# Spectral-feature token embedding, rotary attention and routed mixture-of-experts layer

A Trainium2 kernel in raw Bass, and a series of changes to it. Each change is traced through the code, then its result is given.

The kernel runs three stages: `features` turns token frames into spectral features kept in `zcat`, `attention` embeds, normalises and attends over eight sequences, and `experts` routes each token to expert slots and mixes the results. Each stage gives each engine that it uses its own instruction stream, and explicit semaphores order the streams. In `attention` the tensor engine fills a ring of three PSUM banks counted by `ring_filled`, and the scalar and vector engines empty them and count on `ring_freed_act` and `ring_freed_dve`; a prologue prepares the first sequence and `body` then runs for the first, middle and last sequences. In `experts` one-hot tensors `place_hot` and `tile_hot`, double-buffered over eight groups, are multiplied to invert the slot assignment, after which tokens are gathered, sent through the experts, stored to `yslot` and mixed into the output.

## The inputs

The reference program's inputs, by name, type and shape:

~~~text
x: int32 [8, 1024]
L0_tok_emb_table: float32 [64, 179]
L0_tok_proj_w: float32 [77, 2112]
L0_tok_proj_b: float32 [77]
L0_tok_window: float32 [64]
L0_attn_Wq: float32 [256, 256]
L0_attn_bq: float32 [256]
L0_attn_Wk: float32 [256, 256]
L0_attn_bk: float32 [256]
L0_attn_Wv: float32 [256, 256]
L0_attn_bv: float32 [256]
L0_attn_Wo: float32 [256, 256]
L0_attn_bo: float32 [256]
L0_ffn_w_router: float32 [8, 256]
L0_ffn_w_gate: float32 [512, 256]
L0_ffn_w_down: float32 [8, 256, 512]
~~~

## The kernel

This version passes the check below. Parts that the changes do not touch are left out, as marked.

~~~python
import concourse.bass as bass
from concourse import mybir
from contextlib import ExitStack
F32 = mybir.dt.float32
BF16 = mybir.dt.bfloat16
I32 = mybir.dt.int32
U32 = mybir.dt.uint32
ALU = mybir.AluOpType
ACT = mybir.ActivationFunctionType
AX = mybir.AxisListType
B, T, V, D = 8, 1024, 64, 256
P = 128
NT = T // P
NFFT, NFRAME, NFREQ = 64, 17, 33
DEMB = 179
DST = D - DEMB
BF = B * NFRAME
NH, HD, HALF = 16, 16, 8
GH, NG = 4, 4
NE, HID, CAP = 8, 512, 1280
NTOK = B * T
NTILE = NTOK // P
NSLOT = NE * CAP
SCALE = HD ** -0.5
EPS = 1e-5
STACK = 6 * HD
VW = 32
# ... lines 28 to 30 left out
HEAD_TILES = [
# ... lines 32 to 37 left out
PV_ORDER = [
# ... lines 39 to 44 left out
NSTEP = len(HEAD_TILES)
STEPS = NG * NSTEP
TILES_OF_STEP = [4, 4, 4, 4, 2]
TILES_OF_GROUP = sum(TILES_OF_STEP)
# ... lines 49 to 61 left out
MAXB = max_banks()
MAX_FROM, MAX_TILES = 3, 13
# ... lines 64 to 67 left out
POST_USES = {(2, k): [("aT", k)] for k in range(4)} | {(3, k): [("wo", k)] for k in range(4)} \
    | {(11, k): [("x2T", k)] for k in range(4)} | {(12, 0): [("logit", 0)]}
QK_ORDER = (4, 5, 0, 1, 6, 7, 2, 3)
PRE_USES = {(1, k): [("emb", k)] for k in range(4)} | {(6, k): [("xT", k)] for k in range(4)} \
    | {(7 + k // 4, k % 4): [("qk", QK_ORDER[k])] for k in range(8)} \
    | {(9, k): [("v", 2 * k), ("v", 2 * k + 1)] for k in range(2)}
ROTARY = dict(zip([(s, k) for s in range(8, 14) for k in range(TILES_OF_STEP[s % NSTEP])],
                  [1, 1, 1, 1, 1, 2, 1, 1, 1, 0, 1, 1, 1, 1, 1, 1, 1, 1, 1, 1, 0, 0]))
STORES = {(10, 1): (1, 0), (11, 0): (0, 0), (13, 0): (0, 1), (14, 0): (1, 1)}
def extra_uses(s, k, pre, post):
    return (PRE_USES.get((s, k), []) if pre else []) + (POST_USES.get((s, k), []) if post else [])
# ... lines 79 to 84 left out
def max_turned(s, k, pre):
    g, t = divmod(s, NSTEP)
    return g + 1 if (t, k) == (NSTEP - 1, 1) and (g + 1 < NG or pre) else None
# ... lines 88 to 108 left out
SEGMENTS = {
# ... lines 110 to 117 left out
ACT_USES = ("emb", "xT", "qk", "aT", "x2T")
NB = 3
# ... lines 120 to 142 left out
def build(nc, ins, out):
# ... lines 144 to 146 left out
    with top:
        def dram(name, shape, dt):
            return nc.dram_tensor(name, shape, dt, kind="Internal").ap()
# ... lines 150 to 157 left out
        for name, shape, dt in (("zcat", [P, B, DST], F32), ("logits", [P, NTILE, NE], F32),
                                ("ident", [P, P], F32), ("b16", [P, 5, P], BF16),
                                ("iota", [P, V + 2 + NE + P], F32)):
            keep[name] = top.enter_context(nc.sbuf_tensor(name, shape, dt))
# ... lines 162 to 164 left out
def wait_for(eng, sem, value):
    if not isinstance(value, int) or value > 0:
        eng.wait_ge(sem, value)
def features(nc, scratch, keep, x_frames, pw, window, c_dft, c_ident, c_mask, c_iota):
    ctx = ExitStack()
    with ctx:
        def sb(name, shape, dt=F32):
            return ctx.enter_context(nc.sbuf_tensor(name, shape, dt))
        def sem(name):
            return ctx.enter_context(nc.semaphore(name))
        PER = 7
        groups = [(a, min(PER, BF - a)) for a in range(0, BF, PER)]
        W = 2 * NFREQ
# ... lines 178 to 191 left out
        bank = [ctx.enter_context(nc.psum_tensor(f"f_bank{i}", [P, 512], F32)) for i in range(2)]
        zbank = ctx.enter_context(nc.psum_tensor("zbank", [P, 512], F32))
        tbank = [ctx.enter_context(nc.psum_tensor(f"tbank{i}", [P, 512], F32)) for i in range(2)]
# ... lines 195 to 200 left out
        with nc.Block() as block:
            @block.sync
            def _(sp):
                for dst, src in ((xf_i[:], x_frames), (keep["iota"][:], c_iota), (win[:], window),
                                 (dft[:], c_dft), (keep["ident"][:], c_ident)):
                    sp.dma_start(dst, src).then_inc(loaded, 16)
                sp.dma_start(masks[:], c_mask).then_inc(consts_in, 16)
                sp.dma_start(pw_sb[:], pw).then_inc(consts_in, 16)
                sp.wait_ge(zero_set, 1)
                sp.dma_start(scratch["yslot"][NSLOT:NSLOT + P, :], zero[:]).then_inc(zero_out, 16)
                sp.wait_ge(zero_out, 16)
                sp.wait_ge(consts_in, 32)
            @block.vector
            def _(dve):
                nc.vector.memset(zero[:], 0.0).then_inc(zero_set, 1)
                dve.wait_ge(loaded, 80)
                nc.vector.tensor_copy(xf[:], xf_i[:]).then_inc(ids_float, 1)
                nc.vector.tensor_scalar(dftw[:], dft[:], win[:, 0:1], None, ALU.mult).then_inc(window_on, 1)
                dve.wait_ge(ids_float, 1)
                for n in range(len(groups) + 1):
                    if n < len(groups):
                        a, k = groups[n]
                        if n >= 2:
                            dve.wait_ge(spectrum_done, n - 1)
                        nc.vector.tensor_tensor(
                            onehot[:, n % 2, 0:k, :],
                            xf[:, a:a + k].unsqueeze(2).to_broadcast([NFFT, k, V]),
                            iota[0:NFFT].unsqueeze(1).to_broadcast([NFFT, k, V]),
                            ALU.is_equal).then_inc(onehot_made, 1)
                    if n >= 1:
                        a, k = groups[n - 1]
                        dve.wait_ge(squared, n)
                        nc.vector.tensor_tensor(power[:, a:a + k, :], square[:, (n - 1) % 2, 0:k, 0:NFREQ],
                                                square[:, (n - 1) % 2, 0:k, NFREQ:W], ALU.add).then_inc(powered, 1)
                dve.wait_ge(consts_in, 32)
                nc.vector.tensor_copy(keep["b16"][:], masks[:]).then_inc(masks_kept, 1)
                dve.wait_ge(z_done, 1)
                nc.vector.tensor_copy(zT[:], zbank[0:DST, 0:BF]).then_inc(z_copied, 1)
                for b in range(B):
                    dve.wait_ge(z_turned, b + 1)
                    nc.vector.tensor_copy(keep["zcat"][V:V + NFRAME, b, :],
                                          tbank[b % 2][0:NFRAME, 0:DST]).then_inc(z_kept, 1)
            @block.scalar
            def _(act):
                for n, (a, k) in enumerate(groups):
                    act.wait_ge(spectrum_done, n + 1)
                    if n >= 2:
                        act.wait_ge(powered, n - 1)
                    nc.scalar.activation(square[:, n % 2, 0:k, :],
                                         bank[n % 2][0:V, 0:k * W].rearrange("p (k w) -> p k w", w=W),
                                         ACT.Square).then_inc(squared, 1)
                act.wait_ge(powered, len(groups))
                nc.scalar.activation(mag[:], power[:], ACT.Sqrt).then_inc(mag_done, 1)
            @block.tensor
            def _(pe):
                pe.wait_ge(window_on, 1)
                for n, (a, k) in enumerate(groups):
                    pe.wait_ge(onehot_made, n + 1)
                    if n >= 2:
                        pe.wait_ge(squared, n - 1)
                    for i in range(k):
                        mm = nc.tensor.matmul(bank[n % 2][0:V, i * W:(i + 1) * W], onehot[:, n % 2, i, :],
                                              dftw[:], start=True, stop=True)
                    mm.then_inc(spectrum_done, 1)
                pe.wait_ge(mag_done, 1)
                pe.wait_ge(consts_in, 32)
                for f in range(NFREQ):
                    mm = nc.tensor.matmul(zbank[0:DST, 0:BF], pw_sb[:, f, :], mag[:, :, f],
                                          start=(f == 0), stop=(f == NFREQ - 1))
                mm.then_inc(z_done, 1)
                pe.wait_ge(z_copied, 1)
                for b in range(B):
                    if b >= 2:
                        pe.wait_ge(z_kept, b - 1)
                    nc.tensor.transpose(tbank[b % 2][0:NFRAME, 0:DST], zT[:, b * NFRAME:(b + 1) * NFRAME],
                                        keep["ident"][0:DST, 0:DST]).then_inc(z_turned, 1)
def attention(nc, scratch, keep, x_tok, emb, pb, wq, bq, wk, bk, wv, bv, wo, bo, wr, c_interp, c_rope):
    ctx = ExitStack()
    with ctx:
        def sb(name, shape, dt=F32):
            return ctx.enter_context(nc.sbuf_tensor(name, shape, dt))
        def sem(name):
            return ctx.enter_context(nc.semaphore(name))
        def psum(name, shape):
            return ctx.enter_context(nc.psum_tensor(name, shape, F32))
        ident = keep["ident"]
        identb, mask_q, mask_k = keep["b16"][:, 0, :], keep["b16"][:, 1, :], keep["b16"][:, 2, :]
        KE = V + NFRAME + 1
# ... lines 289 to 321 left out
        sums = sb("sums", [P, 2, 512])
        rec = sb("rec", [P, 4, GH, 1])
        attn = sb("attn", [P, NT, D])
        ring = [psum(f"ring{i}", [P, 512]) for i in range(NB)]
        st = [psum(f"st{i}", [P, T]) for i in range(2)]
        pv = psum("pv", [P, 512])
        emb_in = sem("emb_in")
        weights_in, ids_in, set_once, e_ready = sem("weights_in"), sem("ids_in"), sem("set_once"), sem("e_ready")
        ring_filled, ring_freed_act, ring_freed_dve = sem("ring_filled"), sem("ring_freed_act"), sem("ring_freed_dve")
        stats_done, aggr_done, rstd_done, normed = ([sem(f"{n}{i}") for i in range(2)] for n in
                                                    ("stats_done", "aggr_done", "rstd_done", "normed"))
        h_out, hp_in, hp_biased, h2_out, xn2_out = sem("h_out"), sem("hp_in"), sem("hp_biased"), sem("h2_out"), sem("xn2_out")
        rot_dve, rot_pool = sem("rot_dve"), sem("rot_pool")
# ... lines 335 to 341 left out
        ROT = 10
        LOADS = 6
        NTILES = NG * TILES_OF_GROUP
        N_W = 10
# ... lines 346 to 393 left out
        DVE_ROT, FIRST_ROT = [(0, 0), (1, 1)], [(0, 0), (0, 1), (1, 1)]
# ... lines 395 to 411 left out
        def _(sp):
# ... lines 413 to 417 left out
            def load_ids(rg, b):
                wait_for(sp, ring_filled, rg.start[0])
                sp.nop(nofuse=True)
                sp.dma_start(ids, x_tok[bass.ds(b, 1), :].to_broadcast([V, T])).then_inc(ids_in, 16)
            def store_h(rg, b):
                wait_freed(sp, rg, ("emb", 3))
                sp.nop(nofuse=True)
                sp.dma_start(rows_of("h", b), h[:]).then_inc(h_out, 16)
            def stacks(b, g):
# ... lines 427 to 432 left out
                for row, term, n in ((0, 0, 3), (3, 1, 2), (5, 2, 1)):
                    for i, buf in enumerate((qs, ks)):
# ... lines 435 to 437 left out
                        if i == 1:
                            src = src.to_broadcast([n, HD, GH, T])
                        sp.dma_start(buf[row * HD:(row + n) * HD, g % 2, :, :], src).then_inc(stack_in, 16)
            def shift_rows(rg, g):
                wait_freed(sp, rg, ("mT", g))
                sp.dma_start(qs[STACK:STACK + 2, g % 2, :, :], mT[:]).then_inc(m_rows, 16)
            def load_hp(b):
                wait_for(sp, h2_out, 16 * b)
# ... lines 446 to 453 left out
            def store_xn2(b):
                sp.wait_ge(normed[1], NT * (b + 1))
                sp.nop(nofuse=True)
                sp.dma_start(rows_of("xn2", b), xn[:]).then_inc(xn2_out, 16)
            def body(b, rg, pre, post):
                stacks(b, 1)
                if pre:
# ... lines 461 to 478 left out
            load_ids(rg, 0)
            sp.dma_start(e_lhs[V:KE, :], c_interp).then_inc(emb_in, 16)
            sp.wait_ge(set_once, 1)
            sp.dma_start(e_rhs[0:V, 0:DEMB], emb).then_inc(emb_in, 16)
            sp.dma_start(e_rhs[KE - 1:KE, DEMB:D], pb).then_inc(emb_in, 16)
            for dst, src in w_rows:
                sp.dma_start(dst, src).then_inc(weights_in, 16)
            store_h(rg, 0)
            for i, c in ((0, 0), (0, 1), (1, 0), (1, 1)):
# ... lines 488 to 498 left out
            sp.wait_ge(xn2_out, 16 * B)
            sp.wait_ge(h_out, 16 * B)
            sp.wait_ge(m_rows, 16 * NG * B)
            sp.wait_ge(stack_in, 16 * LOADS * NG * B)
        @block.gpsimd
        def _(pool):
            pool.wait_ge(weights_in, 16 * N_W)
            def copy_values(rg, b, g):
                if rg:
                    wait_freed(pool, rg, ("v", 3))
                wait_for(pool, pv_done, (b - 1) * STEPS + (g + 1) * NSTEP)
                pool.nop(nofuse=True)
                nc.gpsimd.tensor_copy(vals[:, :, g * GH:(g + 1) * GH, 0:HD],
                                      vnext[:, :, g * GH:(g + 1) * GH, :]).then_inc(vals_in, 1)
            def turn(rg, b, i, c):
                for n in range(ROT):
                    rotary(pool, nc.gpsimd, rg, b, i, c, 1, *turn_start(b, i, c), n)
            def add_bias(b):
                pool.wait_ge(hp_in, 16 * (b + 1))
                nc.gpsimd.tensor_tensor(hp[:], hp[:], bo_sb[:].unsqueeze(1).to_broadcast([P, NT, D]),
                                        ALU.add).then_inc(hp_biased, 1)
            def body(b, rg, pre, post):
                if post:
                    copy_values(None, b, 3)
                    add_bias(b - 1)
                if pre:
                    turn(rg, b + 1, 1, 0)
                    copy_values(rg, b + 1, 0)
                    turn(rg, b + 1, 0, 1)
                    for g in (1, 2):
                        copy_values(rg, b + 1, g)
            pool.wait_ge(set_once, 4)
            turn(Ring("pro"), 0, 1, 0)
            for g in range(NG):
                copy_values(Ring("pro"), 0, g)
            body(0, Ring("first"), True, False)
            with pool.Fori(1, B - 1) as b:
                body(b, Ring("mid", b), True, True)
            body(B - 1, Ring("last", B - 1), False, True)
            add_bias(B - 1)
        @block.scalar
        def _(act):
            def evac(rg, use, b):
                name, k = use
                src = filled(act, rg, use)[:]
                if name == "emb":
                    if k == 0:
                        wait_for(act, h_out, 16 * b)
                        wait_for(act, stats_done[0], NT * b)
                        wait_for(act, normed[0], NT * b)
                    nc.scalar.activation(h[:, 2 * k:2 * k + 2, :].rearrange("p t d -> p (t d)"), src,
                                         ACT.Copy).then_inc(ring_freed_act, 1)
                elif name == "qk":
                    i, c, half = k // 4, k // 2 % 2, k % 2
                    nc.scalar.activation(qk[:, i, half, c * 512:(c + 1) * 512], src, ACT.Identity,
                                         bias=qk_bias[:, i, half:half + 1]).then_inc(ring_freed_act, 1)
                else:
                    nc.scalar.activation(xnT[:, :, 256 * k:256 * (k + 1)], src.rearrange("p (c t) -> p c t", c=2),
                                         ACT.Copy).then_inc(ring_freed_act, 1)
            def exps(b, s, k, done):
                t = s % NSTEP
                act.wait_ge(st_done, b * NTILES + done + 1)
                if k == 0:
                    wait_for(act, pv_done, b * STEPS + s - 1)
                dst = probs[:, s % 2, k, :] if t < NSTEP - 1 else probs[:, s % 2, 2 * k:2 * k + 2, 0:512]
                src = st[done % 2][:] if t < NSTEP - 1 else st[done % 2][:].rearrange("p (h q) -> p h q", h=2)
                nc.scalar.activation(dst, src, ACT.Exp, scale=SCALE).then_inc(exp_done, 1)
            def copy_sums(b, g, half):
                if g < 0:
                    b, g = b - 1, NG - 1
                if half == 0:
                    act.wait_ge(pv_half, b * NG + g + 1)
                else:
                    act.wait_ge(pv_done, b * STEPS + (g + 1) * NSTEP)
                wait_for(act, rec_done, 2 * NG * b + 2 * g + half - 1)
                nc.scalar.activation(sums[:, half, :], pv[:], ACT.Copy).then_inc(pv_freed, 1)
            def body(b, rg, pre, post):
                done = 0
                for s in range(STEPS):
# ... lines 578 to 589 left out
            for name in ("emb", "xT"):
                for k in range(4):
                    evac(rg, (name, k), 0)
            act.wait_ge(weights_in, 16 * N_W)
            for k in QK_ORDER:
                evac(rg, ("qk", k), 0)
# ... lines 596 to 601 left out
            for name in ("aT", "x2T"):
                for k in range(4):
                    evac(rg, (name, k), B - 1)
        @block.vector
        def _(dve):
            nc.vector.memset(e_rhs[:], 0.0).then_inc(set_once, 1)
            nc.vector.memset(ks[STACK:STACK + 32, :, :, :], -1.0).then_inc(set_once, 1)
            nc.vector.memset(vals[:], 0.0).then_inc(set_once, 1)
            dve.wait_ge(set_once, 3)
            nc.vector.memset(vals[:, :, :, HD:HD + 1], 1.0).then_inc(set_once, 1)
            def norm_stats(rg, b, f, tiles):
                for t in tiles:
                    wait_freed(dve, rg, (("emb", "wo")[f], t // 2))
                    nc.vector.bn_stats(stats[:, f, t, :], (h, hp)[f][:, t, :]).then_inc(stats_done[f], 1)
            def deviation(b, f):
                dve.wait_ge(stats_done[f], NT * (b + 1))
# ... lines 618 to 623 left out
                def step(ins):
                    ins.then_inc(rstd_done[f], 1)
# ... lines 626 to 633 left out
                for r in range(3):
# ... lines 635 to 640 left out
                    y = rstd[:, f, r % 2]
            def normalise(rg, b, f, tiles):
                if tiles[0] == 0:
                    wait_for(dve, xn2_out, 16 * (b - 2 if f == 0 else b))
                    wait_for(dve, ring_filled, rg.filled(("xT", 3)) if f and ("xT", 3) in rg.at else rg.start[0])
                    dve.nop(nofuse=True)
                for t in tiles:
                    nc.vector.tensor_scalar(xn[:, t, :], (h, hp)[f][:, t, :], mv[:, f, t, 0:1], rstd[:, f, 0, t:t + 1],
                                            ALU.subtract, ALU.mult).then_inc(normed[f], 1)
            def embedding_operands(b):
                dve.wait_ge(ids_in, 16 * (b + 1))
                nc.vector.tensor_scalar(e_lhs[0:V, :], ids, iota_p[0:V], None, ALU.is_equal).then_inc(e_ready, 1)
                nc.vector.tensor_copy(e_rhs[V:V + NFRAME, DEMB:D],
                                      keep["zcat"][V:V + NFRAME, bass.ds(b, 1), :].rearrange("p b d -> p (b d)")
# ... lines 655 to 674 left out
            def scale_half(rg, b, g, half):
# ... lines 676 to 679 left out
                wait_for(dve, ring_freed_dve, rg.start[2] + counts(rg.uses[:n])[2])
                nc.vector.reciprocal(rec[:], src[:, :, :, HD:HD + 1]).then_inc(rec_done, 1)
                dve.wait_ge(rec_done, 2 * NG * b + 2 * g + half + 1)
                dst = attn[:, 4 * half:4 * half + 4, g * GH * HD:(g + 1) * GH * HD]
                nc.vector.tensor_tensor(dst.rearrange("p t (h v) -> p t h v", h=GH), src[:, :, :, 0:HD],
                                        rec[:].to_broadcast([P, 4, GH, HD]), ALU.mult).then_inc(ring_freed_dve, 1)
            def read(rg, use, b):
                name, k = use
                bank = filled(dve, rg, use)
                if name == "v":
                    if k == 0:
                        wait_for(dve, vals_in, NG * b)
                    nc.vector.tensor_tensor(vnext[:, 2 * k:2 * k + 2], bank[:].rearrange("p (t h v) -> p t h v", t=2, h=NH),
                                            bv_sb[:].rearrange("p (h v) -> p h v", h=NH).unsqueeze(1)
                                            .to_broadcast([P, 2, NH, HD]), ALU.add).then_inc(ring_freed_dve, 1)
                elif name == "wo":
                    if k == 0:
# ... lines 697 to 699 left out
                else:
                    nc.vector.tensor_copy(keep["logits"][:, bass.ds(b * NT, NT), :].rearrange("p t e -> p (t e)"),
                                          bank[:, 0:NT * NE]).then_inc(ring_freed_dve, 1)
            def between(rg, b, s, k, pre, post):
                if pre:
                    if (s, k) == (0, 3):
# ... lines 706 to 715 left out
                if post:
# ... lines 717 to 720 left out
                    if s == 10:
                        normalise(rg, b - 1, 1, (2 * k, 2 * k + 1))
            def body(b, rg, pre, post):
                for s in range(STEPS):
                    for k in range(TILES_OF_STEP[s % NSTEP]):
# ... lines 726 to 740 left out
            normalise(rg, 0, 0, range(NT))
            dve.wait_ge(weights_in, 16 * N_W)
            for n in range(ROT):
                dve_rotary(dve, rg, 0, 0, n)
# ... lines 745 to 759 left out
            norm_stats(rg, B - 1, 1, range(NT))
            deviation(B - 1, 1)
            normalise(rg, B - 1, 1, range(NT))
            read(rg, ("logit", 0), B - 1)
        @block.tensor
        def _(pe):
            pe.wait_ge(emb_in, 48)
            pe.wait_ge(set_once, 4)
            def turn_rows(bank, k, src):
                for c in range(2):
                    for u in range(2):
                        mm = nc.tensor.transpose(bank[:, (2 * c + u) * P:(2 * c + u + 1) * P],
                                                 src[:, 2 * k + u, c * P:(c + 1) * P], ident[:])
                return mm
            def rows_product(bank, k, w_sb):
# ... lines 775 to 779 left out
                return mm
            def extra(rg, use, b):
                name, k = use
                bank = take(pe, rg, use)
                if name == "emb":
                    if k == 0:
                        pe.wait_ge(e_ready, 2 * (b + 1))
                    for u in range(2):
                        t = 2 * k + u
                        mm = nc.tensor.matmul(bank[:, u * D:(u + 1) * D], e_lhs[:, t * P:(t + 1) * P], e_rhs[:],
                                              start=True, stop=True)
                elif name in ("xT", "x2T"):
                    pe.wait_ge(normed[0 if name == "xT" else 1], NT * b + 2 * k + 2)
                    mm = turn_rows(bank, k, xn)
                elif name == "aT":
                    if k == 0:
                        wait_freed(pe, rg, ("turn", -1, 1))
                    mm = turn_rows(bank, k, attn)
                elif name == "qk":
                    i, c, half = k // 4, k // 2 % 2, k % 2
                    if k == QK_ORDER[0]:
                        wait_freed(pe, rg, ("xT", 3))
                    for ch in range(2):
                        mm = nc.tensor.matmul(bank[:], (wq_sb, wk_sb)[i][:, ch, half * P:(half + 1) * P],
                                              xnT[:, ch, c * 512:(c + 1) * 512], start=(ch == 0), stop=(ch == 1))
                elif name == "v":
                    mm = rows_product(bank, k, wv_sb)
                elif name == "wo":
                    wait_freed(pe, rg, ("aT", k))
                    mm = rows_product(bank, k, wo_sb)
                else:
                    wait_freed(pe, rg, ("x2T", 3))
                    for t in range(NT):
                        for c in range(2):
                            mm = nc.tensor.matmul(bank[:, t * NE:(t + 1) * NE], xnT[:, c, t * P:(t + 1) * P],
                                                  wr_sb[:, c, :], start=(c == 0), stop=(c == 1))
                mm.then_inc(ring_filled, 1)
            def max_bank(rg, b, g, m):
                i, k0, w, heads, part = MAXB[m]
                bank = take(pe, rg, ("max", g, m))
                if m == 0:
                    pe.wait_ge(stack_in, 16 * LOADS * (NG * b + g + 1))
                diag = P * i if P * i >= k0 and P * (i + 1) <= k0 + w else None
                for n, h_ in enumerate(heads):
                    mm = nc.tensor.matmul(bank[:, n * w:(n + 1) * w], qs[0:STACK, g % 2, h_, P * i:P * (i + 1)],
                                          ks[0:STACK, g % 2, h_, k0:k0 + w], start=True, stop=(diag is None))
                    if diag is not None:
                        o = n * w + diag - k0
                        mm = nc.tensor.matmul(bank[:, o:o + P], identb, mask_q, start=False, stop=True)
                mm.then_inc(ring_filled, 1)
            def max_turn(rg, b, g):
                bank = take(pe, rg, ("mT", g))
                pe.wait_ge(m_parts, NG * b + g + 1)
                pe.nop(nofuse=True)
                nc.tensor.transpose(bank[0:64, 0:64].bitcast(BF16), mparts[:].rearrange("p s h i -> p (s h i)"),
                                    identb).then_inc(ring_filled, 1)
# ... lines 836 to 883 left out
            def body(b, rg, pre, post):
                done = 0
                for s in range(STEPS):
                    tiles = TILES_OF_STEP[s % NSTEP]
                    for k in range(tiles):
                        score_tile(b, s, k, done)
                        done += 1
                        g, ms = max_range(s, k, pre)
                        for m in ms[:2]:
                            max_bank(rg, b, g, m)
                        if max_turned(s, k, pre) is not None:
                            max_turn(rg, b, max_turned(s, k, pre))
                        extras = [(use, b + 1 if (s, k) in PRE_USES else b - 1) for use in extra_uses(s, k, pre, post)]
                        if tiles == 2:
                            for use, seq in extras:
                                extra(rg, use, seq)
                        if s >= 1 or post:
                            at = (b, s - 1) if s else (b - 1, STEPS - 1)
                            if k == 1:
                                sum_step(*at, 0)
                            if k == (2 if tiles > 2 else 1):
                                sum_step(*at, 1)
                        for m in ms[2:]:
                            max_bank(rg, b, g, m)
                        if tiles > 2:
                            for use, seq in extras:
                                extra(rg, use, seq)
                    for g, half in turns_of(s, post):
                        turn_half(rg, b, g, half)
            rg = Ring("pro")
            for name in ("emb", "xT"):
                for k in range(4):
                    extra(rg, (name, k), 0)
            pe.wait_ge(weights_in, 16 * N_W)
            for k in QK_ORDER:
                extra(rg, ("qk", k), 0)
            for k in range(4):
                extra(rg, ("v", k), 0)
            for m in range(len(MAXB)):
                max_bank(rg, -1, NG, m)
            max_turn(rg, -1, NG)
            body(0, Ring("first"), True, False)
            with pe.Fori(1, B - 1) as b:
                body(b, Ring("mid", b), True, True)
            body(B - 1, Ring("last", B - 1), False, True)
# ... lines 929 to 935 left out
def experts(nc, scratch, keep, wg, wd, out):
    ctx = ExitStack()
    with ctx:
        def sb(name, shape, dt=F32):
            return ctx.enter_context(nc.sbuf_tensor(name, shape, dt))
        def sem(name):
            return ctx.enter_context(nc.semaphore(name))
        def psum(name):
            return ctx.enter_context(nc.psum_tensor(name, [P, 512], F32))
        N = NTILE
# ... lines 946 to 955 left out
        NC = NSLOT // P
        TG = 8
# ... lines 958 to 965 left out
        NX = 8
        idx = sb("idx", [P, NX, 2], I32)
        NXS = 5
# ... lines 969 to 971 left out
        UN = 2
        NU = CAP // (UN * P)
# ... lines 974 to 1004 left out
        def store_y(sp, pair, m):
            n = pair * (2 * NU) + m
            wait_for(sp, y_copied, n + 1)
            sp.dma_start(scratch["yslot"][bass.ds(n * UN * P, UN * P), :].rearrange("(t p) d -> p t d", p=P),
                         ys[:, m % 2, :].rearrange("p (t d) -> p t d", t=UN)).then_inc(y_out[m % 2], 16)
        @block.vector
        def _(dve):
            def step(ins):
                count[0] += 1
                ins.then_inc(route_step, 1)
                dve.wait_ge(route_step, count[0])
# ... lines 1016 to 1080 left out
            step(v.reciprocal(o["wden"][:], o["wden"][:]))
            step(v.tensor_tensor(weight[:], weight[:], o["wden"][:].unsqueeze(2).to_broadcast([P, N, 2]), ALU.mult))
            marks["slots"] = count[0]
            step(v.tensor_scalar(slot_hl[:, 0], slot[:], 7, None, ALU.arith_shift_right))
            step(v.tensor_scalar(slot_hl[:, 1], slot[:], P - 1, None, ALU.bitwise_and))
            step(v.tensor_copy(slot_hlf[:], slot_hl[:]))
            step(v.tensor_copy(rows_b[:], c_rows))
            for gr in range(N // TG):
                ts = slice(gr * TG, (gr + 1) * TG)
                if gr >= 2:
                    dve.wait_ge(hot_used, gr - 1)
                v.tensor_tensor(place_hot[:, gr % 2], slot_hlf[:, 1, ts, :].unsqueeze(3).to_broadcast([P, TG, 2, P]),
                                rows_b[:].unsqueeze(1).unsqueeze(1).to_broadcast([P, TG, 2, P]),
                                ALU.is_equal).then_inc(hot_made, 1)
                hot = tile_hot[:, gr % 2]
                v.tensor_tensor(hot[:, :, :, 0, :], slot_hlf[:, 0, ts, :].unsqueeze(3).to_broadcast([P, TG, 2, NC]),
                                rows_b[:, 0:NC].unsqueeze(1).unsqueeze(1).to_broadcast([P, TG, 2, NC]),
                                ALU.is_equal).then_inc(tile_made, 1)
            dve.wait_ge(hot_used, N // TG)
            sums = hbk[0][:, 0:2 * NC].rearrange("p (k c) -> p k c", k=2)
            step(v.tensor_scalar(token_f[:, 1, :], sums[:, 1, :], float(P), None, ALU.mult))
            step(v.tensor_tensor(token_f[:, 0, :], sums[:, 0, :], token_f[:, 1, :], ALU.add))
            step(v.tensor_copy(token[:], token_f[:, 0, :]))
            marks["tokens"] = count[0]
# ... lines 1105 to 1109 left out
            def expert_pair(pair):
                for m in range(2 * NU):
                    n = pair * (2 * NU) + m
                    wait_for(dve, x_turned, n + 1)
                    if m >= 2:
                        wait_for(dve, hid_done, 2 * n - 2)
                    v.tensor_copy(xT[:, m % 2].rearrange("p c t -> p (c t)"), tb[m % 2][:]).then_inc(xT_made, 1)
                    if m >= 2:
                        copy_out(pair, m - 2)
                copy_out(pair, 2 * NU - 2)
                copy_out(pair, 2 * NU - 1)
# ... lines 1121 to 1123 left out
            def tile_group(q):
                for i in range(NX):
# ... lines 1126 to 1132 left out
                    v.scalar_tensor_tensor(hh[:, i, :], ya[:, i, :], wcol[:, i, 0:1], hh[:, i, :],
                                           ALU.mult, ALU.add).then_inc(half_mixed, 1)
                    dve.wait_ge(half_mixed, n + 1)
                    v.scalar_tensor_tensor(oo[:, i, :], yb[:, i, :], wcol[:, i, 1:2], hh[:, i, :],
                                           ALU.mult, ALU.add).then_inc(mixed, 1)
            tile_group(0)
            with dve.Fori(1, N // NX) as q:
                tile_group(q)
        @block.scalar
        def _(act):
            act.wait_ge(route_step, marks["logits"])
            nc.scalar.activation(route["e"][:], route["l"][:], ACT.Exp).then_inc(exp_out, 1)
            for gr in range(N // TG):
                hot = tile_hot[:, gr % 2]
                act.wait_ge(tile_made, gr + 1)
                nc.scalar.activation(hot[:, :, :, 1, :], hot[:, :, :, 0, :], ACT.Copy,
                                     scale=keep["iota"][:, V:V + 1]).then_inc(rows_made, 1)
            def expert_pair(pair):
                for m in range(2 * NU):
                    n = pair * (2 * NU) + m
                    for f in range(2):
                        act.wait_ge(hid_done, 2 * n + f + 1)
                        if m >= 2:
                            act.wait_ge(y_done, n - 1)
                        nc.scalar.activation(hT[:, m % 2, 2 * f:2 * f + 2, :].rearrange("p f t -> p (f t)"),
                                             hbk[2 * (m % 2) + f][:], ACT.Silu).then_inc(h_made, 1)
            expert_pair(0)
            with act.Fori(1, NE // 2) as pair:
                expert_pair(pair)
            def tile_group(q):
                for i in range(NX):
                    n = q * NX + i
                    act.wait_ge(mixed, n + 1)
                    act.nop(nofuse=True)
                    act.dma_start(out[bass.ds(n * P, P), :], oo[:, i, :]).then_inc(o_out[i], 16)
            tile_group(0)
            with act.Fori(1, N // NX) as q:
                tile_group(q)
        @block.tensor
        def _(pe):
            pe.wait_ge(route_step, marks["chosen"])
            for k in range(2):
                nc.tensor.matmul(tb[k][:], keep["b16"][:, 3 + k, :], selb[:].rearrange("p t e -> p (t e)"),
                                 start=True, stop=True).then_inc(tri_done, 1)
            pe.wait_ge(w_in, 16)
            for gr in range(N // TG):
                pe.wait_ge(hot_made, gr + 1)
                pe.wait_ge(rows_made, gr + 1)
                pe.wait_ge(tiles_made, gr + 1)
                for t in range(TG):
                    for k in range(2):
                        mm = nc.tensor.matmul(hbk[0][:, 0:2 * NC], place_hot[:, gr % 2, t, k, :],
                                              tile_hot[:, gr % 2, t, k, 1:3, :].rearrange("p a c -> p (a c)"),
                                              start=(gr == 0 and t == 0 and k == 0),
                                              stop=(gr == N // TG - 1 and t == TG - 1 and k == 1))
# ... lines 1188 to 1194 left out
                wait_for(pe, y_copied, n - 1) if m >= 2 else wait_for(pe, y_copied, pair * (2 * NU))
                for t in range(UN):
                    for f in range(4):
                        mm = nc.tensor.matmul(yb_[m % 2][:, t * D:(t + 1) * D], hT[:, m % 2, f, t * P:(t + 1) * P],
                                              wd_sb[:, m // NU, f, :], start=(f == 0), stop=(f == 3))
                mm.then_inc(y_done, 1)
            def turn_unit(pair, m):
                n = pair * (2 * NU) + m
                pe.wait_ge(xs_in[m % NXS], 32 * (pair * 2 + m // NXS + 1))
                wait_for(pe, xT_made, n - 1 if m >= 2 else pair * (2 * NU))
                for c in range(2):
                    for t in range(UN):
                        mm = nc.tensor.transpose(tb[m % 2][:, (c * UN + t) * P:(c * UN + t + 1) * P],
                                                 xs[:, m % NXS, t, c * P:(c + 1) * P], keep["ident"][:])
                mm.then_inc(x_turned, 1)
            def expert_pair(pair):
                turn_unit(pair, 0)
                for m in range(2 * NU):
                    n = pair * (2 * NU) + m
                    if m + 1 < 2 * NU:
                        turn_unit(pair, m + 1)
                    pe.wait_ge(xT_made, n + 1)
                    wait_for(pe, h_made, 2 * n - 2) if m >= 2 else wait_for(pe, h_made, pair * (4 * NU))
                    for f in range(4):
                        for c in range(2):
                            mm = nc.tensor.matmul(hbk[2 * (m % 2) + f // 2][:, (f % 2) * 256:(f % 2) * 256 + 256],
                                                  wg_sb[:, c, f * P:(f + 1) * P], xT[:, m % 2, c, :],
                                                  start=(c == 0), stop=(c == 1))
                        if f % 2:
                            mm.then_inc(hid_done, 1)
                    if m >= 1:
                        out_rows(pair, m - 1)
                out_rows(pair, 2 * NU - 1)
# ... lines 1228 to 1231 left out
        def _(sp):
            sp.dma_start(wg_sb[:], wg).then_inc(w_in, 16)
            def expert_pair(pair):
                for m in range(2 * NU):
                    n = pair * (2 * NU) + m
                    if m % NU == 0:
                        e = m // NU
                        wait_for(sp, y_done, pair * (2 * NU))
                        sp.dma_start(wd_sb[:, e], wd[bass.ds(pair * 2 + e, 1)].rearrange("o p f d -> (o p) f d")
                                     ).then_inc(wd_in[e], 16)
                    if m >= 3:
                        store_y(sp, pair, m - 3)
                for m in range(2 * NU - 3, 2 * NU):
                    store_y(sp, pair, m)
            expert_pair(0)
            with sp.Fori(1, NE // 2) as pair:
                expert_pair(pair)
            for i in range(2):
                sp.wait_ge(y_out[i], 16 * (n_units // 2))
            def tile_group(q):
                for i in range(NX):
                    n = q * NX + i
                    wait_for(sp, mixed, n - NX + 1)
                    sp.nop(nofuse=True)
                    sp.dma_start(hh[:, i, :], scratch["h2"][bass.ds(n * P, P), :]).then_inc(hh_in[i], 16)
            tile_group(0)
            with sp.Fori(1, N // NX) as q:
                tile_group(q)
            for i in range(NX):
                sp.wait_ge(o_out[i], 16 * (N // NX))
        @block.gpsimd
        def _(pool):
            for gr in range(N // TG):
                hot = tile_hot[:, gr % 2]
                pool.wait_ge(tile_made, gr + 1)
                nc.gpsimd.tensor_tensor(hot[:, :, :, 2, :], hot[:, :, :, 0, :],
                                        c_rows[:, gr * TG:(gr + 1) * TG].unsqueeze(2).unsqueeze(3)
                                        .to_broadcast([P, TG, 2, NC]), ALU.mult).then_inc(tiles_made, 1)
            pool.wait_ge(route_step, marks["tokens"])
            def expert_pair(pair):
                for m in range(2 * NU):
                    n = pair * (2 * NU) + m
                    wait_for(pool, x_turned, n - NXS + 1) if m >= NXS else wait_for(pool, x_turned, pair * (2 * NU))
                    pool.nop(nofuse=True)
                    nc.gpsimd.tensor_copy(xidx[:, m % NXS, :], token[:, bass.ds(n * UN, UN)]).then_inc(idx_set, 1)
                    pool.wait_ge(idx_set, n + 1)
                    pool.nop(nofuse=True)
                    for t in range(UN):
                        nc.gpsimd.indirect_dma_start(
                            xs[:, m % NXS, t, :], None, scratch["xn2"],
                            bass.IndirectOffsetOnAxis(xidx[:, m % NXS, t:t + 1].bitcast(U32), 0)
                            ).then_inc(xs_in[m % NXS], 16)
            expert_pair(0)
            with pool.Fori(1, NE // 2) as pair:
                expert_pair(pair)
            for i in range(2):
                pool.wait_ge(y_out[i], 16 * (n_units // 2))
            def tile_group(q):
                for i in range(NX):
                    n = q * NX + i
                    wait_for(pool, ya_in[i], 32 * q)
                    pool.nop(nofuse=True)
                    nc.gpsimd.tensor_copy(idx[:, i, :], slot[:, bass.ds(n, 1), :].rearrange("p t k -> p (t k)")
                                          ).then_inc(gidx_set, 1)
                for i in range(NX):
                    n = q * NX + i
                    pool.wait_ge(gidx_set, n + 1)
                    wait_for(pool, mixed, n - NX + 1)
                    pool.nop(nofuse=True)
                    for k, dst in enumerate((ya, yb)):
                        nc.gpsimd.indirect_dma_start(
                            dst[:, i, :], None, scratch["yslot"],
                            bass.IndirectOffsetOnAxis(idx[:, i, k:k + 1].bitcast(U32), 0)).then_inc(ya_in[i], 16)
            tile_group(0)
            with pool.Fori(1, N // NX) as q:
                tile_group(q)
# ... lines 1308 to 1334 left out
def kernel(**inputs):
# ... lines 1336 to 1358 left out
    ins = [nc.dram_tensor(k, a.shape, mybir.dt.from_np(a.dtype), kind="ExternalInput").ap() for k, a in arrays.items()]
    out = nc.dram_tensor("out", (NTOK, D), F32, kind="ExternalOutput").ap()
# ... lines 1361 to 1364 left out
~~~

## The check

Each version is built for the chip and then run in the instruction-level simulator with its race detector on. The run must end, and the outputs must be finite and agree with the reference within bounds. A version can fail by a data race (a PSUM bank conflict among them), a semaphore race, a deadlock, NaN or inf, wrong values, a read of memory that it has not written, or a refusal by the build. The simulator fills memory that was never written with NaN and refuses most reads of bytes that still belong to an earlier tile.

## Change 1, to the kernel above

~~~diff
--- before.py
+++ after.py
@@ -325,7 +325,7 @@
         ring = [psum(f"ring{i}", [P, 512]) for i in range(NB)]
         st = [psum(f"st{i}", [P, T]) for i in range(2)]
         pv = psum("pv", [P, 512])
-        emb_in = sem("emb_in")
+        emb_in, values_set = sem("emb_in"), sem("values_set")
         weights_in, ids_in, set_once, e_ready = sem("weights_in"), sem("ids_in"), sem("set_once"), sem("e_ready")
         ring_filled, ring_freed_act, ring_freed_dve = sem("ring_filled"), sem("ring_freed_act"), sem("ring_freed_dve")
         stats_done, aggr_done, rstd_done, normed = ([sem(f"{n}{i}") for i in range(2)] for n in
@@ -502,6 +502,11 @@
             sp.wait_ge(stack_in, 16 * LOADS * NG * B)
         @block.gpsimd
         def _(pool):
+            nc.gpsimd.memset(ks[STACK:STACK + 32, :, :, :], -1.0).then_inc(values_set, 1)
+            pool.wait_ge(values_set, 1)
+            nc.gpsimd.memset(vals[:], 0.0).then_inc(values_set, 1)
+            pool.wait_ge(values_set, 2)
+            nc.gpsimd.memset(vals[:, :, :, HD:HD + 1], 1.0).then_inc(values_set, 1)
             pool.wait_ge(weights_in, 16 * N_W)
             def copy_values(rg, b, g):
                 if rg:
@@ -527,7 +532,7 @@
                     turn(rg, b + 1, 0, 1)
                     for g in (1, 2):
                         copy_values(rg, b + 1, g)
-            pool.wait_ge(set_once, 4)
+            pool.wait_ge(values_set, 3)
             turn(Ring("pro"), 0, 1, 0)
             for g in range(NG):
                 copy_values(Ring("pro"), 0, g)
@@ -605,10 +610,7 @@
         @block.vector
         def _(dve):
             nc.vector.memset(e_rhs[:], 0.0).then_inc(set_once, 1)
-            nc.vector.memset(ks[STACK:STACK + 32, :, :, :], -1.0).then_inc(set_once, 1)
-            nc.vector.memset(vals[:], 0.0).then_inc(set_once, 1)
-            dve.wait_ge(set_once, 3)
-            nc.vector.memset(vals[:, :, :, HD:HD + 1], 1.0).then_inc(set_once, 1)
+            dve.wait_ge(set_once, 1)
             def norm_stats(rg, b, f, tiles):
                 for t in tiles:
                     wait_freed(dve, rg, (("emb", "wo")[f], t // 2))
@@ -764,7 +766,7 @@
         @block.tensor
         def _(pe):
             pe.wait_ge(emb_in, 48)
-            pe.wait_ge(set_once, 4)
+            pe.wait_ge(set_once, 1)
             def turn_rows(bank, k, src):
                 for c in range(2):
                     for u in range(2):
@@ -919,6 +921,7 @@
                 extra(rg, ("qk", k), 0)
             for k in range(4):
                 extra(rg, ("v", k), 0)
+            pe.wait_ge(values_set, 3)
             for m in range(len(MAXB)):
                 max_bank(rg, -1, NG, m)
             max_turn(rg, -1, NG)
~~~

The initial fills of `ks[STACK:STACK + 32]` and `vals` move from the vector engine to GpSimd under a new semaphore `values_set`, and the waits on `set_once` drop to 1. Two things are to be checked: whether every access to those regions of `ks` and `vals` is ordered after the GpSimd fills, and whether every remaining wait on `set_once` matches the single `e_rhs` memset that increments it.

GpSimd fills `ks[STACK:STACK + 32]`, waits for `values_set` at 1, fills all of `vals` with 0.0, waits at 2, and then fills column `HD:HD + 1` with 1.0. The two overlapping `vals` fills are therefore ordered, and the count ends at 3. `copy_values`, which writes columns `0:HD`, follows GpSimd's own `pool.wait_ge(values_set, 3)`. The `stacks` DMAs end below row (5 + 1) * 16 = 96 of `ks`, which is `STACK`, so they miss the filled rows 96 to 127. The tensor engine waits for 3 before the prologue's `max_bank` calls and before every `body`; the `extra` calls ahead of that wait name, in the printed lines, `e_lhs`, `e_rhs`, `xn`, `ident`, `xnT` and weights. Every access is ordered.

`set_once` is incremented once, by the `e_rhs` memset. Its printed waits all ask for 1: the sync engine's before its DMAs into `e_rhs`, the tensor engine's at its start, and `dve.wait_ge(set_once, 1)`. The last one places the vector engine's later copy into `e_rhs[V:V + NFRAME, DEMB:D]` behind the completed memset. One increment satisfies all three.

Verdict: it passes the check.

Result: the version passed the check.

## Change 2, on top of change 1

~~~diff
--- before.py
+++ after.py
@@ -765,8 +765,8 @@
             read(rg, ("logit", 0), B - 1)
         @block.tensor
         def _(pe):
-            pe.wait_ge(emb_in, 48)
-            pe.wait_ge(set_once, 1)
+            pe.wait_ge(weights_in, 16 * N_W)
+            pe.wait_ge(set_once, 4)
             def turn_rows(bank, k, src):
                 for c in range(2):
                     for u in range(2):
@@ -895,10 +895,6 @@
                             max_bank(rg, b, g, m)
                         if max_turned(s, k, pre) is not None:
                             max_turn(rg, b, max_turned(s, k, pre))
-                        extras = [(use, b + 1 if (s, k) in PRE_USES else b - 1) for use in extra_uses(s, k, pre, post)]
-                        if tiles == 2:
-                            for use, seq in extras:
-                                extra(rg, use, seq)
                         if s >= 1 or post:
                             at = (b, s - 1) if s else (b - 1, STEPS - 1)
                             if k == 1:
@@ -907,9 +903,8 @@
                                 sum_step(*at, 1)
                         for m in ms[2:]:
                             max_bank(rg, b, g, m)
-                        if tiles > 2:
-                            for use, seq in extras:
-                                extra(rg, use, seq)
+                        for use in extra_uses(s, k, pre, post):
+                            extra(rg, use, b + 1 if (s, k) in PRE_USES else b - 1)
                     for g, half in turns_of(s, post):
                         turn_half(rg, b, g, half)
             rg = Ring("pro")
~~~

The tensor engine's opening waits become `weights_in` at `16 * N_W` and `set_once` at 4, and `body` issues all extra uses after the last `max_bank` calls. Two things are to be checked: whether the `emb_in` loads into `e_lhs` and `e_rhs` have landed before the first `emb` matmul, and whether the increments of `set_once` in this version add up to 4.

Three DMAs increment `emb_in`, to 48 in all; they write `e_lhs[V:KE, :]` and two parts of `e_rhs`. The replaced `pe.wait_ge(emb_in, 48)` was the only printed wait on them. `weights_in` at 160 counts other DMAs, issued later on the same queue, and the Trainium skill's page "DMA: Bandwidth & Descriptors" states that completion is not FIFO per issuing engine. No printed wait on the `emb_in` loads is left. That fault is not met first, because the next line stops the engine.

In the version it starts from, `set_once` is incremented once, by the `e_rhs` memset; the other three fills count on `values_set`. `pe.wait_ge(set_once, 4)` therefore stays at 1 of 4. The tensor engine issues no `emb` matmul, so `ring_filled` stays 0. The scalar engine's first `evac`, of `("emb", 0)`, parks on its filled bank and never increments `ring_freed_act`. The vector engine's `norm_stats` then parks in `wait_freed` on that same bank. No parked engine holds an increment of `set_once`, so nothing moves again: a deadlock.

Verdict: it deadlocks.

Result: the version deadlocked.

~~~text
DeadlockException: Deadlock detected!
simulate(): machine quiescent with 21 timeline(s) still parked — deadlock:
  core 0 I-1102: parked on SemWait { wait: SyncWait { sync_type: semaphore, id: 122, ant_name: Some("ring_filled"), wait_mode: sem_ge_imm, wait_value: Some(1), wait_reg: None }, receive_overhead_ns: 8 }
  core 0 I-1104: parked on DeviceAcquire { device: Engine { engine: Activation, component: WAIT_STAGE }, role: OTHER, parts: DeviceParts { mask: 65535, mode: 0 } }
  core 0 I-1106: parked on DeviceAcquire { device: Engine { engine: Activation, component: WAIT_STAGE }, role: OTHER, parts: DeviceParts { mask: 65535, mode: 0 } }
  core 0 I-1108: parked on DeviceAcquire { device: Engine { engine: Activation, component: WAIT_STAGE }, role: OTHER, parts: DeviceParts { mask: 65535, mode: 0 } }
[cut]
~~~

## Change 3, to the kernel above

~~~diff
--- before.py
+++ after.py
@@ -763,7 +763,7 @@
             read(rg, ("logit", 0), B - 1)
         @block.tensor
         def _(pe):
-            pe.wait_ge(emb_in, 48)
+            pe.wait_ge(weights_in, 16 * N_W)
             pe.wait_ge(set_once, 4)
             def turn_rows(bank, k, src):
                 for c in range(2):
@@ -893,10 +893,6 @@
                             max_bank(rg, b, g, m)
                         if max_turned(s, k, pre) is not None:
                             max_turn(rg, b, max_turned(s, k, pre))
-                        extras = [(use, b + 1 if (s, k) in PRE_USES else b - 1) for use in extra_uses(s, k, pre, post)]
-                        if tiles == 2:
-                            for use, seq in extras:
-                                extra(rg, use, seq)
                         if s >= 1 or post:
                             at = (b, s - 1) if s else (b - 1, STEPS - 1)
                             if k == 1:
@@ -905,9 +901,8 @@
                                 sum_step(*at, 1)
                         for m in ms[2:]:
                             max_bank(rg, b, g, m)
-                        if tiles > 2:
-                            for use, seq in extras:
-                                extra(rg, use, seq)
+                        for use in extra_uses(s, k, pre, post):
+                            extra(rg, use, b + 1 if (s, k) in PRE_USES else b - 1)
                     for g, half in turns_of(s, post):
                         turn_half(rg, b, g, half)
             rg = Ring("pro")
~~~

The tensor engine's opening wait moves from `emb_in` to `weights_in`, and `body` issues all extra uses after the last `max_bank` calls, also in two-tile steps. Two things are to be checked: whether the order of `take` calls matches the `Ring` use order that the other engines follow, and whether the `emb_in` loads into `e_lhs` and `e_rhs` have landed before the first `emb` matmul.

`extra_uses` yields the same uses with the same sequence index as before, and in four-tile steps they already came after `ms[2:]`. Among the two-tile steps 4, 9, 14 and 19 only step 9 has keys, `(9, 0)` and `(9, 1)` in `PRE_USES`, so only the `v` uses move. What decides lies at the second place.

Three sync-engine DMAs raise `emb_in` to 16, 32 and 48, writing `e_lhs[V:KE, :]` and two parts of `e_rhs`. The replaced `pe.wait_ge(emb_in, 48)` was the only printed wait on that semaphore. `weights_in` at 160 counts later DMAs, and it is no wait on `emb_in`. The sync engine's closing waits name `h2_out`, `xn2_out`, `h_out`, `m_rows` and `stack_in`, not `emb_in`. The program thus ends with no engine ordered after these three increments, which is a semaphore race. The unawaited increments alone fail the check.

Verdict: it fails with a semaphore race.

Result: the version failed with a semaphore race.

~~~text
SemaphoreRace: The program ends on core 0 but no engine of the core is ordered after these semaphore increments. Wait for each on core 0 before the program ends (a plain Pool drain also waits for Pool's own DMAs):
  semaphore $116 emb_in: SP (I-477) (incremented it to 16), SP (I-479) (incremented it to 32), SP (I-480) (incremented it to 48)
~~~

## Change 4, to the kernel above

~~~diff
--- before.py
+++ after.py
@@ -1176,9 +1176,7 @@
                                  start=True, stop=True).then_inc(tri_done, 1)
             pe.wait_ge(w_in, 16)
             for gr in range(N // TG):
-                pe.wait_ge(hot_made, gr + 1)
-                pe.wait_ge(rows_made, gr + 1)
-                pe.wait_ge(tiles_made, gr + 1)
+                pe.wait_ge(hot_made, 3 * (gr + 1))
                 for t in range(TG):
                     for k in range(2):
                         mm = nc.tensor.matmul(hbk[0][:, 0:2 * NC], place_hot[:, gr % 2, t, k, :],
@@ -1198,21 +1196,16 @@
                         mm = nc.tensor.matmul(yb_[m % 2][:, t * D:(t + 1) * D], hT[:, m % 2, f, t * P:(t + 1) * P],
                                               wd_sb[:, m // NU, f, :], start=(f == 0), stop=(f == 3))
                 mm.then_inc(y_done, 1)
-            def turn_unit(pair, m):
-                n = pair * (2 * NU) + m
-                pe.wait_ge(xs_in[m % NXS], 32 * (pair * 2 + m // NXS + 1))
-                wait_for(pe, xT_made, n - 1 if m >= 2 else pair * (2 * NU))
-                for c in range(2):
-                    for t in range(UN):
-                        mm = nc.tensor.transpose(tb[m % 2][:, (c * UN + t) * P:(c * UN + t + 1) * P],
-                                                 xs[:, m % NXS, t, c * P:(c + 1) * P], keep["ident"][:])
-                mm.then_inc(x_turned, 1)
             def expert_pair(pair):
-                turn_unit(pair, 0)
                 for m in range(2 * NU):
                     n = pair * (2 * NU) + m
-                    if m + 1 < 2 * NU:
-                        turn_unit(pair, m + 1)
+                    pe.wait_ge(xs_in[m % NXS], 32 * (pair * 2 + m // NXS + 1))
+                    wait_for(pe, xT_made, n - 1) if m >= 2 else wait_for(pe, xT_made, pair * (2 * NU))
+                    for c in range(2):
+                        for t in range(UN):
+                            mm = nc.tensor.transpose(tb[m % 2][:, (c * UN + t) * P:(c * UN + t + 1) * P],
+                                                     xs[:, m % NXS, t, c * P:(c + 1) * P], keep["ident"][:])
+                    mm.then_inc(x_turned, 1)
                     pe.wait_ge(xT_made, n + 1)
                     wait_for(pe, h_made, 2 * n - 2) if m >= 2 else wait_for(pe, h_made, pair * (4 * NU))
                     for f in range(4):
@@ -1261,12 +1254,6 @@
                 sp.wait_ge(o_out[i], 16 * (N // NX))
         @block.gpsimd
         def _(pool):
-            for gr in range(N // TG):
-                hot = tile_hot[:, gr % 2]
-                pool.wait_ge(tile_made, gr + 1)
-                nc.gpsimd.tensor_tensor(hot[:, :, :, 2, :], hot[:, :, :, 0, :],
-                                        c_rows[:, gr * TG:(gr + 1) * TG].unsqueeze(2).unsqueeze(3)
-                                        .to_broadcast([P, TG, 2, NC]), ALU.mult).then_inc(tiles_made, 1)
             pool.wait_ge(route_step, marks["tokens"])
             def expert_pair(pair):
                 for m in range(2 * NU):
~~~

The tensor engine replaces its three waits per group with `hot_made` at `3 * (gr + 1)`, `turn_unit` is inlined without its one-unit lead, and GpSimd's `tile_hot` loop is removed. Two things are to be checked: whether plane 2 of `tile_hot` is written before the matmuls read `1:3`, and whether the increments of `hot_made` reach the awaited value in every group.

Plane 2 of `tile_hot` had one printed writer, the GpSimd loop with `hot[:, :, :, 2, :]`, and the diff removes it. The matmuls still read `tile_hot[:, gr % 2, t, k, 1:3, :]`, so they would take a plane that no printed line writes. Plane 1 is still written by the scalar engine, yet the tensor engine no longer waits on `rows_made`. Both faults lie behind the tensor engine's wait on `hot_made`, and that wait is met first.

The vector engine increments `hot_made` once per group, with `place_hot`; `tile_hot` plane 0 counts on `tile_made`. Group 0 of the tensor engine asks for 3 * (0 + 1) = 3. The vector engine raises the count to 1 in group 0 and to 2 in group 1. At `gr` = 2 it meets `dve.wait_ge(hot_used, gr - 1)`, which asks for 1, before it can write `place_hot` again. The tensor engine, which reads those buffers, has not issued its first group matmul, as it is waiting for the third increment. Each holds the other with `hot_made` at 2 of 3: a deadlock. Over all 8 groups the count would reach only 8 against the 24 asked for.

Verdict: it deadlocks.

Result: the version deadlocked.

~~~text
DeadlockException: Deadlock detected!
simulate(): machine quiescent with 63 timeline(s) still parked — deadlock:
  core 0 I-10103: parked on DeviceAcquire { device: Engine { engine: PE, component: WAIT_STAGE }, role: OTHER, parts: DeviceParts { mask: 65535, mode: 0 } }
  core 0 I-10103: parked on SemWait { wait: SyncWait { sync_type: semaphore, id: 159, ant_name: Some("hot_made"), wait_mode: sem_ge_imm, wait_value: Some(3), wait_reg: None }, receive_overhead_ns: 29 }
  core 0 I-10104: parked on DeviceAcquire { device: Engine { engine: PE, component: WAIT_STAGE }, role: OTHER, parts: DeviceParts { mask: 65535, mode: 0 } }
  core 0 I-10105: parked on DeviceAcquire { device: Engine { engine: PE, component: WAIT_STAGE }, role: OTHER, parts: DeviceParts { mask: 65535, mode: 0 } }
[cut]
~~~
